# A change to a kernel

A Trainium2 kernel in Tile for eight cores. Each change is traced through the code before it is run; then its result is given, and at the end why.

## The inputs

From the reference program:

~~~python
kernel_name = 'mk_xattn_seq_d2_seqx_r2_630cf9'
~~~

The reference program's inputs, by name, type and shape, before any split over the cores:

~~~text
x: bfloat16 [32, 224, 512]
ctx_512: bfloat16 [32, 750, 256]
L0_xattn_Wq: bfloat16 [512, 512]
L0_xattn_bq: bfloat16 [512]
L0_xattn_Wk: bfloat16 [256, 512]
L0_xattn_bk: bfloat16 [512]
L0_xattn_Wv: bfloat16 [256, 512]
L0_xattn_bv: bfloat16 [512]
L0_xattn_gamma: bfloat16 [512]
L0_xattn_beta: bfloat16 [512]
L1_xattn_Wq: bfloat16 [512, 512]
L1_xattn_bq: bfloat16 [512]
L1_xattn_Wk: bfloat16 [256, 512]
L1_xattn_bk: bfloat16 [512]
L1_xattn_Wv: bfloat16 [256, 512]
L1_xattn_bv: bfloat16 [512]
L1_xattn_gamma: bfloat16 [512]
L1_xattn_beta: bfloat16 [512]
~~~

## The kernel

This version passes the check below.

~~~python
import math
import concourse.bass as bass
from concourse import mybir
from concourse.libnrt import (
    PhysicalAddress,
    get_dma_mask_from_physical,
    logical_to_physical_core_id,
)
from concourse.masks import make_identity
AF = mybir.ActivationFunctionType
ALU = mybir.AluOpType
BF = mybir.dt.bfloat16
F32 = mybir.dt.float32
PSUM = bass.MemoryType.PSUM
NB = 4
T = 224
TH = 112
M = 750
MP = 125
NJ = 6
E = 512
L = 256
SCALE = 1.0 / math.sqrt(E)
EPS = 1e-6
def input_shard_spec():
    b = (("core_a", "core_b", "hbm"), None, None)
    return {"x": b, "ctx_512": b}
def kernel(tc, ins, outs):
    nc = tc.nc
    out = outs[0]
    nc.scalar.preload_act_table_set("natural_log_exp_and_others")
    with (
        tc.tile_pool(name="const", bufs=1) as cp,
        tc.tile_pool(name="work", bufs=2) as wp,
        tc.tile_pool(name="ps", bufs=1, space=PSUM) as pp,
    ):
        wq, wk, wv, bkc, gb, bb = {}, {}, {}, {}, {}, {}
        W = {(l, n): ins[f"L{l}_xattn_{n}"][:] for l in (0, 1) for n in ("Wq", "Wk", "Wv", "bk", "bv", "gamma", "beta")}
        for l in (0, 1):
            wq[l] = cp.tile([128, 4, E], BF, name=f"wq{l}")
            wk[l] = cp.tile([128, 2, E], BF, name=f"wk{l}")
            wv[l] = cp.tile([128, 2, E], BF, name=f"wv{l}")
            bkc[l] = cp.tile([128, 4], BF, name=f"bkc{l}")
            gb[l] = cp.tile([TH, E], BF, name=f"gb{l}")
            bb[l] = cp.tile([TH, E], BF, name=f"bb{l}")
        gcol = cp.tile([128, 4], BF, name="gcol")
        xn = cp.tile([113, 2 * NB, E], BF, name="xn")
        yn = cp.tile([113, 2 * NB, E], BF, name="yn")
        cn = cp.tile([MP, NB, NJ, L], BF, name="cn")
        def load_w(l):
            nc.sync.dma_start(out=wk[l][:], in_=W[l, "Wk"].rearrange("(k p) e -> p k e", p=128))
            nc.sync.dma_start(out=bkc[l][:], in_=W[l, "bk"].rearrange("(k p) -> p k", p=128))
            nc.sync.dma_start(out=wq[l][:], in_=W[l, "Wq"].rearrange("(k p) e -> p k e", p=128))
        def load_b(b):
            nc.sync.dma_start(out=xn[0:TH, 2 * b:2 * b + 2, :], in_=ins["x"][b].rearrange("(h p) e -> p h e", p=TH))
            nc.sync.dma_start(out=cn[:, b], in_=ins["ctx_512"][b].rearrange("(j p) l -> p j l", p=MP))
        with tc.manual_schedule(engines={mybir.EngineType.PE, mybir.EngineType.Activation, mybir.EngineType.DVE}):
            wz = cp.tile([128, 512], BF, name="wz")
            nc.vector.memset(wz[:], 0.0)
            wps = pp.tile([128, 512], F32, name="tr", bufs=1)
            for _ in range(9):
                nc.tensor.matmul(wps[:], wz[:, 0:128], wz[:], start=True, stop=True)
            load_w(0)
            load_b(0)
            load_b(1)
            nc.sync.dma_start(out=wv[0][:], in_=W[0, "Wv"].rearrange("(k p) e -> p k e", p=128))
            nc.gpsimd.dma_start(out=xn[TH:113, :, :], in_=W[0, "bv"].unsqueeze(0).unsqueeze(0).to_broadcast([1, 2 * NB, E]))
            nc.gpsimd.dma_start(out=yn[TH:113, :, :], in_=W[1, "bv"].unsqueeze(0).unsqueeze(0).to_broadcast([1, 2 * NB, E]))
            nc.gpsimd.dma_start(out=gcol[:], in_=W[0, "gamma"].rearrange("(k p) -> p k", p=128))
            load_b(2)
            load_b(3)
            load_w(1)
            for l in (0, 1):
                if l == 1:
                    nc.sync.dma_start(out=wv[1][:], in_=W[1, "Wv"].rearrange("(k p) e -> p k e", p=128))
                nc.sync.dma_start(out=gb[l][:], in_=W[l, "gamma"].unsqueeze(0).to_broadcast([TH, E]))
                nc.sync.dma_start(out=bb[l][:], in_=W[l, "beta"].unsqueeze(0).to_broadcast([TH, E]))
            idn = cp.tile([128, 128], BF, name="idn")
            make_identity(nc, idn[:])
            ipat = cp.tile([113, 2, TH], BF, name="ipat")
            for h in range(2):
                nc.vector.tensor_copy(ipat[:, h, :], idn[0:113, 0:TH])
            ipat_fix = ipat
            epsc = cp.tile([128, 1], F32, name="epsc")
            nc.vector.memset(epsc[:], EPS)
            rz = [cp.tile([MP, NJ, 113], BF, name=f"rz{i}") for i in range(2)]
            for t in rz:
                nc.vector.memset(t[:], 0.0)
            ctxT = cp.tile([128, NB, 2, NJ, 128], BF, name="ctxT")
            xT = [cp.tile([128, 4, NB * T], BF, name=f"xT{l}") for l in (0, 1)]
            def tpose(dst, src, on_act):
                if on_act:
                    nc.scalar.activation(dst, src, AF.Copy)
                else:
                    nc.vector.tensor_copy(dst, src)
            A = [cp.tile([128, 4, L], BF, name=f"A{l}") for l in (0, 1)]
            arep = [cp.tile([128, 4, 128], BF, name=f"arep{l}") for l in (0, 1)]
            wT = {}
            def w_tk(l):
                wqT = wp.tile([128, 4, 4, 128], BF, name="wqT")
                wkT = wp.tile([128, 4, L + 1], BF, name="wkT")
                wT[l] = (wqT, wkT)
                tk = pp.tile([128, 4, L], BF, name="tr", bufs=1)
                for ft in range(4):
                    for lt in range(2):
                        nc.tensor.transpose(tk[:, ft, lt * 128:lt * 128 + 128], wk[l][:, lt, ft * 128:ft * 128 + 128], idn[:])
                nc.vector.tensor_copy(wkT[:, 0:2, 0:L], tk[:, 0:2, :])
                nc.scalar.activation(wkT[:, 2:4, 0:L], tk[:, 2:4, :], AF.Copy)
                nc.vector.tensor_copy(wkT[:, :, L], bkc[l][:])
            def w_tq(l, q):
                wqT = wT[l][0]
                tq = pp.tile([128, 2, 4, 128], BF, name="pr", bufs=2)
                for i in range(2):
                    for ft in range(4):
                        et = 2 * q + i
                        nc.tensor.transpose(tq[:, i, ft, :], wq[l][:, et, ft * 128:ft * 128 + 128], idn[:])
                nc.vector.tensor_copy(wqT[:, 2 * q], tq[:, 0])
                nc.scalar.activation(wqT[:, 2 * q + 1], tq[:, 1], AF.Copy)
            def w_a(l, et):
                wqT, wkT = wT[l]
                if l == 0:
                    ap = pp.tile([128, 512], F32, name="qk", bufs=1) if et % 2 == 0 else pp.tile([128, 512], F32, name="pc", bufs=1)
                else:
                    ap = pp.tile([128, 512], F32, name="tr", bufs=1)
                for ft in range(4):
                    nc.tensor.matmul(ap[:, 0:L + 1], wqT[:, et, ft, :], wkT[:, ft, :], start=(ft == 0), stop=(ft == 3))
                if l == 0:
                    nc.scalar.activation(A[l][:, et, :], ap[:, 0:L], AF.Copy)
                    nc.vector.tensor_copy(arep[l][:, et, :], ap[:, L:L + 1].to_broadcast([128, 128]))
                else:
                    nc.vector.tensor_scalar(A[l][:, et, :], ap[:, 0:L], gcol[:, et:et + 1], None, op0=ALU.mult)
                    nc.vector.tensor_scalar(arep[l][:, et, :], ap[:, L:L + 1].to_broadcast([128, 128]),
                                            gcol[:, et:et + 1], None, op0=ALU.mult)
            def prep_x(b):
                t = pp.tile([128, 4, 2, TH], BF, name="tr", bufs=1)
                for h in range(2):
                    for et in range(4):
                        nc.tensor.transpose(t[:, et, h, :], xn[0:TH, 2 * b + h, et * 128:et * 128 + 128], idn[0:TH, 0:TH])
                nc.vector.tensor_copy(xT[0][:, :, b * T:b * T + T], t[:].rearrange("p e h t -> p e (h t)"))
            def prep_c(b, lt, on_act):
                t = pp.tile([128, 8, 128], BF, name="pr", bufs=2)
                for j in range(NJ):
                    nc.tensor.transpose(t[:, j, 0:MP], cn[:, b, j, lt * 128:lt * 128 + 128], idn[0:MP, 0:MP])
                tpose(ctxT[:, b, lt, :, 0:MP], t[:, 0:NJ, 0:MP], on_act)
            class Step:
                def __init__(self, l, b):
                    self.l, self.b = l, b
                def q(self):
                    l, b = self.l, self.b
                    qk = pp.tile([128, 2, T], F32, name="qk", bufs=1)
                    for lt in range(2):
                        for et in range(4):
                            nc.tensor.matmul(qk[:, lt, :], A[l][:, et, lt * 128:lt * 128 + 128],
                                             xT[l][:, et, b * T:b * T + T], start=(et == 0), stop=(et == 3))
                    sp = pp.tile([128, 512], F32, name="sp", bufs=1)
                    for et in range(4):
                        nc.tensor.matmul(sp[:, 0:T], arep[l][:, et, :], xT[l][:, et, b * T:b * T + T],
                                         start=(et == 0), stop=(et == 3))
                    self.qkT = wp.tile([128, 2, T], BF, name="qkT")
                    nc.scalar.activation(self.qkT[:], qk[:], AF.Copy)
                    self.sb = wp.tile([128, T], F32, name="sb")
                    nc.scalar.activation(self.sb[:], sp[:, 0:T], AF.Copy)
                    self.lo = wp.tile([MP, NJ, T], F32, name="lo")
                    self.nm = wp.tile([MP, NJ], F32, name="nm")
                    self.zs = wp.tile([MP, NJ], F32, name="zs")
                    self.P = wp.tile([MP, NJ, T], BF, name="P")
                    self.lg = {}
                def logits(self, jp):
                    lg = self.lg[jp] = pp.tile([MP, 2, 256], F32, name="lg", bufs=2)
                    for i in range(2):
                        j = 2 * jp + i
                        for lt in range(2):
                            nc.tensor.matmul(lg[:, i, 0:T], ctxT[:, self.b, lt, j, 0:MP], self.qkT[:, lt, :],
                                             start=(lt == 0), stop=(lt == 1))
                def ttr(self, j):
                    nc.vector.tensor_tensor_reduce(self.lo[:, j, :], self.lg[j // 2][:, j % 2, 0:T], self.sb[0:MP, :],
                                                   -SCALE, 3.0e38, op0=ALU.add, op1=ALU.min,
                                                   accum_out=self.nm[:, j:j + 1])
                def ex(self, j):
                    nc.scalar.activation(self.P[:, j, :], self.lo[:, j, :], AF.Exp, bias=self.nm[:, j:j + 1], scale=-1.0,
                                         accum_out=self.zs[:, j:j + 1])
                def rc(self):
                    self.r = wp.tile([MP, NJ], F32, name="r")
                    nc.vector.reciprocal(self.r[:], self.zs[:])
                    self.rz = rz[self.b % 2]
                    nc.vector.tensor_copy(self.rz[:, :, TH], self.r[:])
                    self.cs_t = wp.tile([MP, NJ, L], BF, name="cs")
                def cs(self, j):
                    nc.vector.tensor_scalar(self.cs_t[:, j, :], cn[:, self.b, j, :], self.r[:, j:j + 1], None, op0=ALU.mult)
                def p1(self):
                    p1 = pp.tile([128, 512], F32, name="sp", bufs=1)
                    for j in range(NJ):
                        nc.tensor.matmul(p1[0:113, 0:T], self.rz[:, j, :], self.P[:, j, :],
                                         start=(j == 0), stop=(j == NJ - 1))
                    self.lm = wp.tile([113, 2, TH], BF, name="lm")
                    nc.vector.tensor_tensor(self.lm[:], p1[0:113, 0:T].rearrange("p (h t) -> p h t", h=2), ipat[:],
                                            op=ALU.add)
                def pc(self, lt):
                    if lt == 0:
                        self.pc_t = pp.tile([128, 2, T], F32, name="pc", bufs=1)
                    for j in range(NJ):
                        nc.tensor.matmul(self.pc_t[:, lt, :], self.cs_t[:, j, lt * 128:lt * 128 + 128], self.P[:, j, :],
                                         start=(j == 0), stop=(j == NJ - 1))
                def pcev(self):
                    self.pcT = wp.tile([128, 2, T], BF, name="pcT")
                    nc.scalar.activation(self.pcT[:], self.pc_t[:], AF.Copy)
                def pr(self, h):
                    l, b = self.l, self.b
                    res = xn if l == 0 else yn
                    if h == 0:
                        self.st = wp.tile([TH, 2, 6], F32, name="st")
                        self.mv = wp.tile([TH, 2, 2], F32, name="mv")
                        self.rs_t = wp.tile([TH, 2], F32, name="rs")
                        self.nmr = wp.tile([TH, 2], F32, name="nmr")
                        self.n = wp.tile([TH, 2, E], BF, name="n")
                        self.prs = {}
                    pr = self.prs[h] = pp.tile([TH, E], F32, name="pr", bufs=2)
                    nc.tensor.matmul(pr[:], self.lm[:, h, :], res[:, 2 * b + h, :], start=True, stop=False)
                    for lt in range(2):
                        nc.tensor.matmul(pr[:], self.pcT[:, lt, h * TH:h * TH + TH], wv[l][:, lt, :],
                                         start=False, stop=(lt == 1))
                def bn(self, h):
                    nc.vector.bn_stats(self.st[:, h, :], self.prs[h][:])
                    nc.vector.bn_aggr(self.mv[:, h, :], self.st[:, h, :])
                def rs(self, h0=0, h1=2):
                    rs, mv = self.rs_t[:, h0:h1], self.mv[:, h0:h1]
                    nc.scalar.activation(rs, mv[:, :, 1], AF.Ln, bias=epsc[0:TH, :])
                    nc.scalar.activation(rs, rs, AF.Exp, scale=-0.5)
                    nc.vector.scalar_tensor_tensor(self.nmr[:, h0:h1], mv[:, :, 0], -1.0, rs, op0=ALU.mult, op1=ALU.mult)
                def norm(self, h):
                    nc.scalar.activation(self.n[:, h, :], self.prs[h][:], AF.Identity, bias=self.nmr[:, h:h + 1],
                                         scale=self.rs_t[:, h:h + 1])
                def ntr(self):
                    t = pp.tile([128, 4, 2, TH], BF, name="tr", bufs=1)
                    for h in range(2):
                        for et in range(4):
                            nc.tensor.transpose(t[:, et, h, :], self.n[:, h, et * 128:et * 128 + 128], idn[0:TH, 0:TH])
                    nc.vector.tensor_copy(xT[1][:, :, self.b * T:self.b * T + T], t[:].rearrange("p e h t -> p e (h t)"))
                def affine(self, h, eng):
                    g = wp.tile([TH, E], BF, name="g")
                    eng.tensor_tensor(g[:], self.n[:, h, :], gb[self.l][:], op=ALU.mult)
                    if self.l == 0:
                        dst = yn[0:TH, 2 * self.b + h, :]
                    else:
                        p = [p for p in pieces[self.b] if p[0] <= h < p[1]][0]
                        dst = fin[self.b, p][:, h - p[0], :]
                    eng.tensor_tensor(dst, g[:], bb[self.l][:], op=ALU.add)
            pieces = {b: [(0, 2)] for b in range(NB)}
            pieces[NB - 1] = [(0, 1), (1, 2)]
            recv = {(b, p): cp.tile([TH, 8, p[1] - p[0], E], BF, name=f"recv{b}_{p[0]}") for b in range(NB) for p in pieces[b]}
            keys = list(recv)
            fin = {(b, p): cp.tile([TH, p[1] - p[0], E], BF, name=f"fin{b}_{p[0]}") for b, p in keys}
            def send(cc, b, pc):
                key = (b, pc)
                h0, h1 = pc
                rv, sem = recv[key], cc.sems[keys.index(key)]
                for arm in tc.SwitchCoreId([mybir.EngineType.Pool, mybir.EngineType.SP], n=128):
                    me = arm.logical % 8
                    base = arm.logical - me
                    root = logical_to_physical_core_id(base, arm.node_id_4)
                    if me:
                        pa = PhysicalAddress.from_phys(root, node_id=arm.node_id_4)
                        cc.remote_dma(rv[:, me], fin[key][:], remote_sem=sem, pid=pa.pnc,
                                      routing_id=pa.rid,
                                      dma_engine_mask=get_dma_mask_from_physical(arm.pa.phys, root))
                    else:
                        if key == keys[0]:
                            cc.wait_entry_barrier(synchronizes=[t[:] for t in recv.values()])
                        n_inc = 0
                        for k in range(1, 8):
                            src = logical_to_physical_core_id(base + k, arm.node_id_4)
                            n_inc += bin(get_dma_mask_from_physical(src, root)).count("1")
                        ov = out[:].rearrange("(r b) (h p) e -> p r b h e", b=NB, p=TH)
                        nc.sync.dma_start(out=ov[:, 0, b, h0:h1], in_=fin[key][:])
                        cc.wait_inc(sem, n_inc, acquire=[rv[:]])
                        for h in range(h0, h1):
                            nc.sync.dma_start(out=ov[:, 1:8, b, h], in_=rv[:, 1:8, h - h0])
            S = [Step(0, b) for b in range(NB)] + [Step(1, b) for b in range(NB)]
            w_tk(0)
            w_tq(0, 0)
            w_tq(0, 1)
            prep_x(0)
            for et in range(4):
                w_a(0, et)
            prep_c(0, 0, False)
            prep_c(0, 1, True)
            S[0].q()
            prep_x(1)
            prep_c(1, 0, False)
            prep_c(1, 1, True)
            with tc.collective(replica_groups=[list(range(8))], shared_outs=[t[:] for t in recv.values()],
                               sems=len(keys)) as cc:
                for i in range(-1, 8):
                    nx = S[i + 1] if i + 1 < 8 else None
                    cu = S[i] if i >= 0 else None
                    pv = S[i - 1] if i >= 1 else None
                    qq = S[i + 2] if i + 2 < 8 else None
                    if nx:
                        nx.logits(0)
                        nx.logits(1)
                        nx.ttr(0)
                        nx.ex(0)
                    if pv:
                        pv.rs()
                    if nx:
                        nx.ttr(1)
                        nx.ex(1)
                    if cu:
                        cu.p1()
                    if pv:
                        pv.norm(0)
                    if nx:
                        nx.ttr(2)
                        nx.ex(2)
                    if cu:
                        cu.pc(0)
                    if pv:
                        pv.norm(1)
                    if nx:
                        nx.logits(2)
                        nx.ttr(3)
                        nx.ex(3)
                        nx.ttr(4)
                        nx.ttr(5)
                    if cu:
                        cu.pc(1)
                        cu.pcev()
                    if nx:
                        nx.ex(4)
                        nx.ex(5)
                    if pv:
                        if pv.l == 0:
                            pv.ntr()
                            pv.affine(0, nc.gpsimd)
                            pv.affine(1, nc.gpsimd)
                        else:
                            pv.affine(0, nc.gpsimd)
                            pv.affine(1, nc.vector)
                            for p in pieces[pv.b]:
                                send(cc, pv.b, p)
                    if i == -1:
                        prep_x(2)
                        prep_c(2, 0, False)
                        prep_c(2, 1, True)
                    if i == 0:
                        prep_x(3)
                        prep_c(3, 0, False)
                        prep_c(3, 1, True)
                    if i == 1:
                        w_tk(1)
                        w_tq(1, 0)
                        w_tq(1, 1)
                        for et in range(4):
                            w_a(1, et)
                    if qq:
                        qq.q()
                    if nx:
                        nx.rc()
                        for j in range(3):
                            nx.cs(j)
                    if cu:
                        cu.pr(0)
                        cu.bn(0)
                        cu.pr(1)
                    if nx:
                        for j in range(3, 6):
                            nx.cs(j)
                    if cu:
                        cu.bn(1)
                la = S[7]
                for h, p in enumerate(pieces[NB - 1]):
                    la.rs(h, h + 1)
                    la.norm(h)
                    la.affine(h, nc.vector)
                    send(cc, NB - 1, p)
~~~

## The check

Each version is built for the chip and then run in the instruction-level simulator with its race detector on. The run must end, and the outputs must be finite and agree with the reference within bounds. A version can fail by a data race, a semaphore race, a deadlock, NaN or inf, wrong values, a read of memory that it has not written, or a refusal by the build. The simulator fills memory that was never written with NaN and refuses most reads of bytes that still belong to an earlier tile. Tile gives a tile its slot at its first write; tiles of one tag take their slots in the order in which the code first writes them, while other ready work may be reordered; a deadlock over slots is found when the kernel is built.

## Change 1, to the kernel above

~~~diff
--- before.py
+++ after.py
@@ -54,7 +54,7 @@
         def load_b(b):
             nc.sync.dma_start(out=xn[0:TH, 2 * b:2 * b + 2, :], in_=ins["x"][b].rearrange("(h p) e -> p h e", p=TH))
             nc.sync.dma_start(out=cn[:, b], in_=ins["ctx_512"][b].rearrange("(j p) l -> p j l", p=MP))
-        with tc.manual_schedule(engines={mybir.EngineType.PE, mybir.EngineType.Activation, mybir.EngineType.DVE}):
+        with tc.manual_schedule(engines={mybir.EngineType.PE, mybir.EngineType.Activation, mybir.EngineType.DVE, mybir.EngineType.Pool}):
             wz = cp.tile([128, 512], BF, name="wz")
             nc.vector.memset(wz[:], 0.0)
             wps = pp.tile([128, 512], F32, name="tr", bufs=1)
@@ -68,8 +68,8 @@
             nc.gpsimd.dma_start(out=yn[TH:113, :, :], in_=W[1, "bv"].unsqueeze(0).unsqueeze(0).to_broadcast([1, 2 * NB, E]))
             nc.gpsimd.dma_start(out=gcol[:], in_=W[0, "gamma"].rearrange("(k p) -> p k", p=128))
             load_b(2)
+            load_w(1)
             load_b(3)
-            load_w(1)
             for l in (0, 1):
                 if l == 1:
                     nc.sync.dma_start(out=wv[1][:], in_=W[1, "Wv"].rearrange("(k p) e -> p k e", p=128))
@@ -81,8 +81,8 @@
             for h in range(2):
                 nc.vector.tensor_copy(ipat[:, h, :], idn[0:113, 0:TH])
             ipat_fix = ipat
-            epsc = cp.tile([128, 1], F32, name="epsc")
-            nc.vector.memset(epsc[:], EPS)
+            halfc = cp.tile([128, 1], F32, name="halfc")
+            nc.vector.memset(halfc[:], -0.5)
             rz = [cp.tile([MP, NJ, 113], BF, name=f"rz{i}") for i in range(2)]
             for t in rz:
                 nc.vector.memset(t[:], 0.0)
@@ -96,6 +96,8 @@
             A = [cp.tile([128, 4, L], BF, name=f"A{l}") for l in (0, 1)]
             arep = [cp.tile([128, 4, 128], BF, name=f"arep{l}") for l in (0, 1)]
             wT = {}
+            gcolf = cp.tile([128, 4], F32, name="gcolf")
+            banks = {"lg": 2, "qk": 1, "sp": 1, "pc": 1, "pr": 2, "tr": 1}
             def w_tk(l):
                 wqT = wp.tile([128, 4, 4, 128], BF, name="wqT")
                 wkT = wp.tile([128, 4, L + 1], BF, name="wkT")
@@ -104,44 +106,49 @@
                 for ft in range(4):
                     for lt in range(2):
                         nc.tensor.transpose(tk[:, ft, lt * 128:lt * 128 + 128], wk[l][:, lt, ft * 128:ft * 128 + 128], idn[:])
-                nc.vector.tensor_copy(wkT[:, 0:2, 0:L], tk[:, 0:2, :])
-                nc.scalar.activation(wkT[:, 2:4, 0:L], tk[:, 2:4, :], AF.Copy)
-                nc.vector.tensor_copy(wkT[:, :, L], bkc[l][:])
-            def w_tq(l, q):
+                def ev():
+                    nc.vector.tensor_copy(wkT[:, 0:2, 0:L], tk[:, 0:2, :])
+                    nc.scalar.activation(wkT[:, 2:4, 0:L], tk[:, 2:4, :], AF.Copy)
+                    nc.vector.tensor_copy(wkT[:, :, L], bkc[l][:])
+                    if l:
+                        nc.vector.tensor_copy(gcolf[:], gcol[:])
+                return ev
+            def w_tq(l, q, bank):
                 wqT = wT[l][0]
-                tq = pp.tile([128, 2, 4, 128], BF, name="pr", bufs=2)
+                tq = pp.tile([128, 2, 4, 128], BF, name=bank, bufs=banks[bank])
                 for i in range(2):
                     for ft in range(4):
                         et = 2 * q + i
                         nc.tensor.transpose(tq[:, i, ft, :], wq[l][:, et, ft * 128:ft * 128 + 128], idn[:])
-                nc.vector.tensor_copy(wqT[:, 2 * q], tq[:, 0])
-                nc.scalar.activation(wqT[:, 2 * q + 1], tq[:, 1], AF.Copy)
-            def w_a(l, et):
+                def ev():
+                    nc.vector.tensor_copy(wqT[:, 2 * q], tq[:, 0])
+                    nc.scalar.activation(wqT[:, 2 * q + 1], tq[:, 1], AF.Copy)
+                return ev
+            def w_a(l, et, bank):
                 wqT, wkT = wT[l]
-                if l == 0:
-                    ap = pp.tile([128, 512], F32, name="qk", bufs=1) if et % 2 == 0 else pp.tile([128, 512], F32, name="pc", bufs=1)
-                else:
-                    ap = pp.tile([128, 512], F32, name="tr", bufs=1)
+                ap = pp.tile([128, 512], F32, name=bank, bufs=banks[bank])
                 for ft in range(4):
                     nc.tensor.matmul(ap[:, 0:L + 1], wqT[:, et, ft, :], wkT[:, ft, :], start=(ft == 0), stop=(ft == 3))
-                if l == 0:
-                    nc.scalar.activation(A[l][:, et, :], ap[:, 0:L], AF.Copy)
-                    nc.vector.tensor_copy(arep[l][:, et, :], ap[:, L:L + 1].to_broadcast([128, 128]))
-                else:
-                    nc.vector.tensor_scalar(A[l][:, et, :], ap[:, 0:L], gcol[:, et:et + 1], None, op0=ALU.mult)
-                    nc.vector.tensor_scalar(arep[l][:, et, :], ap[:, L:L + 1].to_broadcast([128, 128]),
-                                            gcol[:, et:et + 1], None, op0=ALU.mult)
+                def ev():
+                    if l == 0:
+                        nc.scalar.activation(A[l][:, et, :], ap[:, 0:L], AF.Copy)
+                        nc.vector.tensor_copy(arep[l][:, et, :], ap[:, L:L + 1].to_broadcast([128, 128]))
+                    else:
+                        nc.scalar.activation(A[l][:, et, :], ap[:, 0:L], AF.Copy, scale=gcolf[:, et:et + 1])
+                        nc.vector.tensor_scalar(arep[l][:, et, :], ap[:, L:L + 1].to_broadcast([128, 128]),
+                                                gcolf[:, et:et + 1], None, op0=ALU.mult)
+                return ev
             def prep_x(b):
                 t = pp.tile([128, 4, 2, TH], BF, name="tr", bufs=1)
                 for h in range(2):
                     for et in range(4):
                         nc.tensor.transpose(t[:, et, h, :], xn[0:TH, 2 * b + h, et * 128:et * 128 + 128], idn[0:TH, 0:TH])
-                nc.vector.tensor_copy(xT[0][:, :, b * T:b * T + T], t[:].rearrange("p e h t -> p e (h t)"))
-            def prep_c(b, lt, on_act):
-                t = pp.tile([128, 8, 128], BF, name="pr", bufs=2)
+                return lambda: nc.vector.tensor_copy(xT[0][:, :, b * T:b * T + T], t[:].rearrange("p e h t -> p e (h t)"))
+            def prep_c(b, lt, on_act, bank="tr"):
+                t = pp.tile([128, 8, 128], BF, name=bank, bufs=banks[bank])
                 for j in range(NJ):
                     nc.tensor.transpose(t[:, j, 0:MP], cn[:, b, j, lt * 128:lt * 128 + 128], idn[0:MP, 0:MP])
-                tpose(ctxT[:, b, lt, :, 0:MP], t[:, 0:NJ, 0:MP], on_act)
+                return lambda: tpose(ctxT[:, b, lt, :, 0:MP], t[:, 0:NJ, 0:MP], on_act)
             class Step:
                 def __init__(self, l, b):
                     self.l, self.b = l, b
@@ -156,6 +163,9 @@
                     for et in range(4):
                         nc.tensor.matmul(sp[:, 0:T], arep[l][:, et, :], xT[l][:, et, b * T:b * T + T],
                                          start=(et == 0), stop=(et == 3))
+                    self.qk_t, self.s_t = qk, sp
+                def qev(self):
+                    qk, sp = self.qk_t, self.s_t
                     self.qkT = wp.tile([128, 2, T], BF, name="qkT")
                     nc.scalar.activation(self.qkT[:], qk[:], AF.Copy)
                     self.sb = wp.tile([128, T], F32, name="sb")
@@ -179,12 +189,14 @@
                 def ex(self, j):
                     nc.scalar.activation(self.P[:, j, :], self.lo[:, j, :], AF.Exp, bias=self.nm[:, j:j + 1], scale=-1.0,
                                          accum_out=self.zs[:, j:j + 1])
-                def rc(self):
-                    self.r = wp.tile([MP, NJ], F32, name="r")
-                    nc.vector.reciprocal(self.r[:], self.zs[:])
-                    self.rz = rz[self.b % 2]
+                def rc(self, j0, j1):
+                    if j0 == 0:
+                        self.r = wp.tile([MP, NJ], F32, name="r")
+                        self.rz = rz[self.b % 2]
+                        self.cs_t = wp.tile([MP, NJ, L], BF, name="cs")
+                    nc.vector.reciprocal(self.r[:, j0:j1], self.zs[:, j0:j1])
+                def rzc(self):
                     nc.vector.tensor_copy(self.rz[:, :, TH], self.r[:])
-                    self.cs_t = wp.tile([MP, NJ, L], BF, name="cs")
                 def cs(self, j):
                     nc.vector.tensor_scalar(self.cs_t[:, j, :], cn[:, self.b, j, :], self.r[:, j:j + 1], None, op0=ALU.mult)
                 def p1(self):
@@ -192,6 +204,9 @@
                     for j in range(NJ):
                         nc.tensor.matmul(p1[0:113, 0:T], self.rz[:, j, :], self.P[:, j, :],
                                          start=(j == 0), stop=(j == NJ - 1))
+                    self.p1_t = p1
+                def lmev(self):
+                    p1 = self.p1_t
                     self.lm = wp.tile([113, 2, TH], BF, name="lm")
                     nc.vector.tensor_tensor(self.lm[:], p1[0:113, 0:T].rearrange("p (h t) -> p h t", h=2), ipat[:],
                                             op=ALU.add)
@@ -222,11 +237,11 @@
                 def bn(self, h):
                     nc.vector.bn_stats(self.st[:, h, :], self.prs[h][:])
                     nc.vector.bn_aggr(self.mv[:, h, :], self.st[:, h, :])
-                def rs(self, h0=0, h1=2):
-                    rs, mv = self.rs_t[:, h0:h1], self.mv[:, h0:h1]
-                    nc.scalar.activation(rs, mv[:, :, 1], AF.Ln, bias=epsc[0:TH, :])
-                    nc.scalar.activation(rs, rs, AF.Exp, scale=-0.5)
-                    nc.vector.scalar_tensor_tensor(self.nmr[:, h0:h1], mv[:, :, 0], -1.0, rs, op0=ALU.mult, op1=ALU.mult)
+                def rs(self, h):
+                    rs, mv = self.rs_t[:, h:h + 1], self.mv[:, h, :]
+                    nc.gpsimd.tensor_scalar(rs, mv[:, 1:2], EPS, None, op0=ALU.add)
+                    nc.gpsimd.tensor_tensor(rs, rs, halfc[0:TH, :], op=ALU.pow)
+                    nc.gpsimd.tensor_scalar(self.nmr[:, h:h + 1], mv[:, 0:1], rs, -1.0, op0=ALU.mult, op1=ALU.mult)
                 def norm(self, h):
                     nc.scalar.activation(self.n[:, h, :], self.prs[h][:], AF.Identity, bias=self.nmr[:, h:h + 1],
                                          scale=self.rs_t[:, h:h + 1])
@@ -235,7 +250,8 @@
                     for h in range(2):
                         for et in range(4):
                             nc.tensor.transpose(t[:, et, h, :], self.n[:, h, et * 128:et * 128 + 128], idn[0:TH, 0:TH])
-                    nc.vector.tensor_copy(xT[1][:, :, self.b * T:self.b * T + T], t[:].rearrange("p e h t -> p e (h t)"))
+                    return lambda: nc.vector.tensor_copy(xT[1][:, :, self.b * T:self.b * T + T],
+                                                         t[:].rearrange("p e h t -> p e (h t)"))
                 def affine(self, h, eng):
                     g = wp.tile([TH, E], BF, name="g")
                     eng.tensor_tensor(g[:], self.n[:, h, :], gb[self.l][:], op=ALU.mult)
@@ -276,100 +292,106 @@
                         for h in range(h0, h1):
                             nc.sync.dma_start(out=ov[:, 1:8, b, h], in_=rv[:, 1:8, h - h0])
             S = [Step(0, b) for b in range(NB)] + [Step(1, b) for b in range(NB)]
-            w_tk(0)
-            w_tq(0, 0)
-            w_tq(0, 1)
-            prep_x(0)
+            w_tk(0)()
+            ev = [w_tq(0, 0, "pr"), w_tq(0, 1, "pr")]
+            ev.append(prep_x(0))
+            for e in ev:
+                e()
             for et in range(4):
-                w_a(0, et)
-            prep_c(0, 0, False)
-            prep_c(0, 1, True)
+                w_a(0, et, ("qk", "pc", "lg", "lg")[et])()
+            ev = [prep_c(0, 0, False, "pr"), prep_c(0, 1, True, "pr")]
             S[0].q()
-            prep_x(1)
-            prep_c(1, 0, False)
-            prep_c(1, 1, True)
+            for e in ev:
+                e()
+            S[0].qev()
+            fill = {
+                0: [lambda: prep_x(1), lambda: prep_c(1, 0, True), lambda: prep_c(1, 1, False), lambda: prep_x(2),
+                    lambda: prep_c(2, 0, True), lambda: prep_c(2, 1, False)],
+                1: [lambda: prep_x(3), lambda: w_tk(1), lambda: w_tq(1, 0, "tr"), lambda: w_tq(1, 1, "tr")],
+                2: [lambda: S[0].ntr(), lambda: prep_c(3, 0, True), lambda: prep_c(3, 1, False),
+                    lambda: w_a(1, 0, "tr"), lambda: w_a(1, 1, "tr")],
+                3: [lambda: w_a(1, 2, "tr"), lambda: w_a(1, 3, "tr"), lambda: None, lambda: S[1].ntr()],
+                4: [lambda: None, lambda: None, lambda: S[2].ntr()],
+                5: [lambda: None, lambda: None, lambda: S[3].ntr()],
+            }
             with tc.collective(replica_groups=[list(range(8))], shared_outs=[t[:] for t in recv.values()],
                                sems=len(keys)) as cc:
-                for i in range(-1, 8):
-                    nx = S[i + 1] if i + 1 < 8 else None
-                    cu = S[i] if i >= 0 else None
-                    pv = S[i - 1] if i >= 1 else None
-                    qq = S[i + 2] if i + 2 < 8 else None
+                for k in range(9):
+                    nx = S[k] if k < 8 else None
+                    pv = S[k - 1] if k >= 1 else None
+                    qq = S[k + 1] if k + 1 < 8 else None
+                    fl = list(fill.get(k, []))
+                    pend = []
+                    def filler():
+                        while pend:
+                            pend.pop()()
+                        if fl:
+                            e = fl.pop(0)()
+                            if e:
+                                pend.append(e)
+                    last = k == 8
+                    if pv:
+                        pv.lmev()
+                        pv.pcev()
                     if nx:
                         nx.logits(0)
                         nx.logits(1)
-                        nx.ttr(0)
-                        nx.ex(0)
-                    if pv:
-                        pv.rs()
-                    if nx:
-                        nx.ttr(1)
-                        nx.ex(1)
-                    if cu:
-                        cu.p1()
+                    if not pv:
+                        filler()
+                    if nx:
+                        for j in range(4):
+                            nx.ttr(j)
+                            nx.ex(j)
+                    if pv:
+                        pv.pr(0)
+                        pv.bn(0)
+                        pv.rs(0)
+                    filler()
+                    if nx:
+                        nx.logits(2)
                     if pv:
                         pv.norm(0)
                     if nx:
-                        nx.ttr(2)
-                        nx.ex(2)
-                    if cu:
-                        cu.pc(0)
-                    if pv:
-                        pv.norm(1)
-                    if nx:
-                        nx.logits(2)
-                        nx.ttr(3)
-                        nx.ex(3)
                         nx.ttr(4)
                         nx.ttr(5)
-                    if cu:
-                        cu.pc(1)
-                        cu.pcev()
-                    if nx:
                         nx.ex(4)
                         nx.ex(5)
-                    if pv:
-                        if pv.l == 0:
-                            pv.ntr()
-                            pv.affine(0, nc.gpsimd)
-                            pv.affine(1, nc.gpsimd)
-                        else:
-                            pv.affine(0, nc.gpsimd)
-                            pv.affine(1, nc.vector)
+                        nx.rc(0, 4)
+                        nx.cs(0)
+                    if pv:
+                        pv.pr(1)
+                        pv.bn(1)
+                        pv.rs(1)
+                    filler()
+                    if nx:
+                        for j in range(1, 4):
+                            nx.cs(j)
+                    if pv:
+                        pv.norm(1)
+                    if qq:
+                        qq.q()
+                    if nx:
+                        nx.rc(4, 6)
+                        nx.cs(4)
+                        nx.cs(5)
+                        nx.rzc()
+                    if qq:
+                        qq.qev()
+                    filler()
+                    if nx:
+                        nx.pc(0)
+                    filler()
+                    if nx:
+                        nx.pc(1)
+                    filler()
+                    if nx:
+                        nx.p1()
+                    filler()
+                    filler()
+                    assert not fl and not pend
+                    if pv:
+                        for h in range(2):
+                            pv.affine(h, nc.vector if last else nc.gpsimd)
+                        if pv.l == 1:
                             for p in pieces[pv.b]:
                                 send(cc, pv.b, p)
-                    if i == -1:
-                        prep_x(2)
-                        prep_c(2, 0, False)
-                        prep_c(2, 1, True)
-                    if i == 0:
-                        prep_x(3)
-                        prep_c(3, 0, False)
-                        prep_c(3, 1, True)
-                    if i == 1:
-                        w_tk(1)
-                        w_tq(1, 0)
-                        w_tq(1, 1)
-                        for et in range(4):
-                            w_a(1, et)
-                    if qq:
-                        qq.q()
-                    if nx:
-                        nx.rc()
-                        for j in range(3):
-                            nx.cs(j)
-                    if cu:
-                        cu.pr(0)
-                        cu.bn(0)
-                        cu.pr(1)
-                    if nx:
-                        for j in range(3, 6):
-                            nx.cs(j)
-                    if cu:
-                        cu.bn(1)
-                la = S[7]
-                for h, p in enumerate(pieces[NB - 1]):
-                    la.rs(h, h + 1)
-                    la.norm(h)
-                    la.affine(h, nc.vector)
-                    send(cc, NB - 1, p)
~~~

### Trace

1. Hunks, in order.
- `manual_schedule` gains Pool, so Pool also follows code order.
- `load_w(1)` moves ahead of `load_b(3)` on the sync queue.
- `epsc` becomes `halfc` [128,1] F32, filled with -0.5.
- New `gcolf` [128,4] F32 and a dict `banks` with the bufs of each PSUM tag.
- `w_tk`, `w_tq`, `w_a`, `prep_x`, `prep_c` and `ntr` now emit the PE part at once and return a closure that emits the evacuation. Banks are chosen by name.
- `q` splits into `q`/`qev`, `p1` into `p1`/`lmev`, `rc` into `rc(j0,j1)`/`rzc`.
- `rs(h)` moves from ACT to Pool: add EPS, pow with `halfc`, multiply by -1.
- The main loop becomes `for k in range(9)` with `fill` lists, `pend` and `filler()`. Sends stay on `pieces`.

2. PSUM space. The tags are lg 2, qk 1, sp 1, pc 1, pr 2, tr 1: 8 banks. The largest tiles, among them [128,512] F32, [128,8,128] BF and [128,4,256] BF, are 2 KiB each. The Trainium skill's PSUM page gives 8 banks of 2 KiB per partition, so this fits exactly as before. SBUF growth is 32 bytes per partition for `gcolf` (16 bytes, padded to 32).

3. Prologue. `w_tk(0)()` evacuates tr. The two `w_tq` tiles take both pr slots, `prep_x(0)` takes tr, and the three closures run. `w_a(0, et, ...)()` evacuates at once in qk, pc, lg, lg. The two `prep_c(0, ...)` tiles take pr, whose earlier readers are already emitted. `S[0].q()` takes qk (evacuated by `w_a(0,0)`) and sp. All of A[0] and arep[0] is written before this read. Closed.

4. New operands. Pool's `rs` reads `mv`, `halfc` and `rs_t`, all SBUF, so the rule that GpSimd cannot touch PSUM holds. `halfc` is written by a DVE memset near the top; no use of `epsc` is left in the changed lines. `rs` writes `rs_t[:, h]`, then reads and writes it in place; the dependence is within tracked tiles. The value is (var+EPS)^-0.5, and `nmr` is mean·rs·(-1), as before. Whether the builder accepts `ALU.pow` on Pool, or `AF.Copy` with a pointer `scale`, is not shown. The skill describes scale as an immediate or a [128,1] pointer in general. No fault can be taken from it.

5. `gcolf` is written in `w_tk(1)`'s closure, and first read in `w_a(1,0)`'s closure. The first is popped at k=1, the second at k=2. Closed.

6. Tag tr. `filler` runs `while pend: pend.pop()()` before `fl.pop(0)()`, so each tr tile is evacuated in code before the next one is first written. With one slot no cycle arises. Across iterations, `assert not fl and not pend` needs enough calls: k=0 has 8 calls for 6 items, k≥1 has 7 calls for at most 5. The last call always leaves `pend` empty. Closed.

7. Other tags. sp at a trip k≥1: `pv.lmev()` reads p1 of S[k-1], then `qq.q()` writes sp, `qq.qev()` reads it, and `nx.p1()` writes it again. pc: `pv.pcev()` precedes `nx.pc(0)`. lg: `logits(2)` comes after ttr(0) and ttr(1) of the first tile. pr: `pr(0)` and `pr(1)` reuse slots whose `norm` was emitted at the preceding trip. No wait points forward.

8. Trip k=0. Calls: prep_x(1) before the ttrs, prep_c(1,0) after ttr(0..3), prep_c(1,1) before cs(1). The xT closure of batch 1 runs at call 2, ahead of `S[1].q()`. The rest brings x(2), c(2,0), c(2,1). `rc(0,4)` covers `r` for cs(0..3), `rc(4,6)` for cs(4) and cs(5), and `rzc` precedes `p1`. Closed.

9. Trip k=1. With `pv` set, the call under `if not pv` is skipped. Call 1 follows `pv.rs(0)`, call 2 follows `pv.rs(1)`, then comes `qq.q()`, and call 3 follows `qq.qev()`. So two calls precede `q`, and the closure of the item begun at call 2 is popped only at call 3. At k=1 this is prep_x(3), w_tk(1) | w_tq(1,0), w_tq(1,1). `S[2].q()` needs xT[0] of batch 2, written at k=0. Closed.

10. Trip k=2. Items: S[0].ntr, prep_c(3,0) | prep_c(3,1), w_a(1,0), w_a(1,1). `S[3].q()` needs xT[0] of batch 3, evacuated at k=1. The closure of w_a(1,1), begun at call 5, is popped at call 6. After this trip A[1] and arep[1] are written for et = 0 and 1, and xT[1] for batch 0.

11. Trip k=3. `3: [lambda: w_a(1, 2, "tr"), lambda: w_a(1, 3, "tr"), lambda: None, ...]`. Here `qq = S[4]`, the first layer-1 step, and `q` reads `A[l][:, et, lt * 128:...]` and `arep[l][:, et, :]` for et in 0..3. Is et=3 written by then? Call 1 emits the w_a(1,2) matmuls. Call 2 emits the w_a(1,2) evacuation, then the w_a(1,3) matmuls, and leaves that evacuation in `pend`. Nothing between call 2 and `qq.q()` (cs(1..3), `norm(1)`) pops `pend`. Then `S[4].q()` is emitted. Only call 3, after `qq.qev()`, emits `nc.scalar.activation(A[l][:, et, :], ...)` and the `arep` write for et=3. The read precedes the only write of A[1][:,3,:] and arep[1][:,3,:].

12. Can ordering rescue it? Dependencies follow code order: the later write becomes a write-after-read and waits for PE. PE is manually scheduled, so `q` stays where the code puts it. A[1] and arep[1] are `cp` tiles with their own names and bufs=1, and have had their slots since the et=0 write. So the bytes of et=3 belong to the right tile but have never been written.

13. What is seen: those bytes hold NaN by the check's fill. The matmul with et=3 puts NaN in all of qk and sp. `qev` copies it to qkT and `sb`, then logits, exp and every later value of S[4] carry NaN. No cycle arises: `qev` waits on `q`, and the et=3 evacuation waits on `w_a(1,3)` and `q`, all emitted earlier.

14. Remaining trips. S[5].q at k=4 needs xT[1] batch 1: S[1].ntr at call 4 of k=3, popped at call 5. S[6].q and S[7].q get theirs from call 3 of k=4 and k=5, popped at call 4. The `n` tile (bufs=2) of S[1] is still held until S[3].norm at k=4, after its `ntr`. Sends keep the order of `keys`, with `fin` written by `affine` just before.

15. Weighing. Step 11 is certain on every schedule, since it is fixed by the emission order. The unknowns of step 4 could give a build refusal but nothing printed supports one. The fault is a read of never-written bytes in a tile that owns its slot; since such bytes are filled with NaN rather than refused, it should show as NaN in S[4]'s qk and sp. A report as an unwritten read is the second possibility.

Verdict before the run: it produces NaN or inf (chance of passing: 4 in 100).

### Result

The version read memory that it had not written, or went out of bounds.

~~~text
concourse.bass_interp.WorkerFailure: Worker process crashed during simulation: 1 (exit code 1), 2 (exit code 1), 3 (exit code 1), 4 (exit code 1), 5 (exit code 1), 6 (exit code 1), 7 (exit code 1), 8 (exit code 1)
Worker 1 raised RuntimeError: Attempt to read data for sbuf tensor A1_175 (id: 32) accessed memory that's uninitialized
(The other workers' errors are in this exception's `raised`, and on stderr.)
~~~

## Trying a fix

Step 11 of the trace already found this fault. The sbuf tensor A1_175 in Worker 1's message is A[1], whose et=3 quarter `S[4].q()` reads at k=3 while its evacuation waits in `pend`. Both last `w_a` evacuations must precede that read, so `w_a(1, 2)` moves to k=2.

~~~diff
--- before.py
+++ after.py
@@ -310,6 +310,6 @@
                 1: [lambda: prep_x(3), lambda: w_tk(1), lambda: w_tq(1, 0, "tr"), lambda: w_tq(1, 1, "tr")],
                 2: [lambda: S[0].ntr(), lambda: prep_c(3, 0, True), lambda: prep_c(3, 1, False),
-                    lambda: w_a(1, 0, "tr"), lambda: w_a(1, 1, "tr")],
-                3: [lambda: w_a(1, 2, "tr"), lambda: w_a(1, 3, "tr"), lambda: None, lambda: S[1].ntr()],
+                    lambda: w_a(1, 0, "tr"), lambda: w_a(1, 1, "tr"), lambda: w_a(1, 2, "tr")],
+                3: [lambda: w_a(1, 3, "tr"), lambda: None, lambda: None, lambda: S[1].ntr()],
                 4: [lambda: None, lambda: None, lambda: S[2].ntr()],
                 5: [lambda: None, lambda: None, lambda: S[3].ntr()],
~~~

At k=2 six items meet seven filler calls, so call 7 emits the evacuation of `w_a(1, 2)` and the assert holds. At k=3 call 1 starts `w_a(1, 3)` and call 2 evacuates it before `qq.q()`. `S[1].ntr()` stays at call 4, and tag tr still alternates write and evacuation. No tile is added. The remaining risk is a fault in the Pool arithmetic, or in the layer-1 trips or the sends that the stopped run had not reached. Chance of passing: 89 in 100.

The patched version passed the check.

The run confirms that the patched version passes, `ALU.pow` on Pool and the layer-1 trips included; it was not run on a chip. The patch cures the fault: every part of `A[1]` and `arep[1]` is emitted before `S[4].q()` reads it. It takes back nothing of the change: it moves `w_a(1, 2)` from k=3 to k=2, whose last pop now falls on call 7, and starts `w_a(1, 3)` one call earlier, with an added `lambda: None` that keeps `S[1].ntr()` at call 4. A further `filler()` just before `qq.q()` would be another place to mend (not run).

## Why change 1 failed

The rule comes from the code: a closure's write takes effect where `filler()` pops it, not where its PE part is emitted, and a read emitted before that pop cannot depend on the write.

In the passing kernel all four `w_a(1, et)` calls evacuate immediately, at i == 1, one trip before `qq.q()` runs for `S[4]` at i == 2.

A chip would be harmed too (not run): the later write can only wait for the PE read, so layer 1, batch 0 would use whatever SBUF held.

The trace in hindsight. The cause was right, the predicted symptom was not: the trace forecast NaN, while the simulator refused the read as "uninitialized", the second possibility of step 15. Step 11 decided it, with steps 6, 9 and 10 counting the calls correctly. Step 13, "`qev` copies it to qkT and `sb`", is false for this run, which stopped at the read. Step 15, "filled with NaN rather than refused", is false for the same reason. Step 7, "reuse slots whose `norm` was emitted at the preceding trip", is false at k=1: k=0 has no `norm`, and `prep_c(0, ...)` held those slots, with its evacuations emitted before the loop. Step 4 left `ALU.pow` on Pool and pointer `scale` open; the patched version passed with both. Step 1's "`rs(h)` moves from ACT to Pool" is only partly true: `nmr` came from DVE, by `nc.vector.scalar_tensor_tensor`.

To carry over. When a change defers evacuations into a queue of closures, count the pops, not the pushes, that precede each reader. Here the item started at the last `filler()` before `qq.q()` is still unwritten when `q` reads it.
